# First version of a raw-Bass DLRM tower: table gather, three CIN layers pipelined across tiles of 64 samples, and the top MLP

A Trainium2 kernel in raw Bass, reviewed for correctness before it was run.

## The reference

~~~python
import numpy as np
import jax
import jax.numpy as jnp
def _softmax(x, axis=-1):
    return jax.nn.softmax(x, axis=axis)
def _gelu(x):
    return jax.nn.gelu(x, approximate=True)
def _silu(x):
    return jax.nn.silu(x)
def _sigmoid(x):
    return jax.nn.sigmoid(x)
def _layernorm(x, axis=-1, eps=1e-05):
    m = jnp.mean(x, axis=axis, keepdims=True)
    v = jnp.var(x, axis=axis, keepdims=True)
    return (x - m) / jnp.sqrt(v + eps)
def _scatter_add(tgt, idx, src, axis=0):
    return tgt.at[idx].add(src)
def _segment_sum(src, seg, n):
    return jax.ops.segment_sum(src, seg, n)
kernel_name = 'mk_dlrm_tower_d1_rec_r8_7016a3'
def setup_inputs(seed: int=0):
    np.random.seed(seed)
    _w = jnp.asarray
    def _rec_inputs():
        import jax
        import jax.numpy as jnp
        _tk = jax.random.key(seed)
        dense_ctx = jax.random.normal(jax.random.fold_in(_tk, 190), (1024, 16), jnp.float32)
        ids = jnp.stack([jax.random.randint(jax.random.fold_in(_tk, 200 + f), (1024,), 0, v, jnp.int32) for f, v in enumerate([1250, 1000, 12500, 1250, 125000, 12500, 1250, 1250, 1250, 1250, 1000, 1250, 1000, 125000, 1000, 125000, 1250, 1250, 12500, 125000, 12500, 12500, 1250, 1000, 1250, 1000, 1250, 125000, 12500, 1000, 1000, 1000, 12500, 1250, 1250, 125000, 125000, 1250, 1000])], axis=1)
        tbl_0 = 0.05 * jax.random.normal(jax.random.fold_in(_tk, 500 + 0), (1250, 16), jnp.float32)
        tbl_1 = 0.05 * jax.random.normal(jax.random.fold_in(_tk, 500 + 1), (1000, 16), jnp.float32)
        tbl_2 = 0.05 * jax.random.normal(jax.random.fold_in(_tk, 500 + 2), (12500, 16), jnp.float32)
        tbl_3 = 0.05 * jax.random.normal(jax.random.fold_in(_tk, 500 + 3), (1250, 16), jnp.float32)
        tbl_4 = 0.05 * jax.random.normal(jax.random.fold_in(_tk, 500 + 4), (125000, 16), jnp.float32)
        tbl_5 = 0.05 * jax.random.normal(jax.random.fold_in(_tk, 500 + 5), (12500, 16), jnp.float32)
        tbl_6 = 0.05 * jax.random.normal(jax.random.fold_in(_tk, 500 + 6), (1250, 16), jnp.float32)
        tbl_7 = 0.05 * jax.random.normal(jax.random.fold_in(_tk, 500 + 7), (1250, 16), jnp.float32)
        tbl_8 = 0.05 * jax.random.normal(jax.random.fold_in(_tk, 500 + 8), (1250, 16), jnp.float32)
        tbl_9 = 0.05 * jax.random.normal(jax.random.fold_in(_tk, 500 + 9), (1250, 16), jnp.float32)
        tbl_10 = 0.05 * jax.random.normal(jax.random.fold_in(_tk, 500 + 10), (1000, 16), jnp.float32)
        tbl_11 = 0.05 * jax.random.normal(jax.random.fold_in(_tk, 500 + 11), (1250, 16), jnp.float32)
        tbl_12 = 0.05 * jax.random.normal(jax.random.fold_in(_tk, 500 + 12), (1000, 16), jnp.float32)
        tbl_13 = 0.05 * jax.random.normal(jax.random.fold_in(_tk, 500 + 13), (125000, 16), jnp.float32)
        tbl_14 = 0.05 * jax.random.normal(jax.random.fold_in(_tk, 500 + 14), (1000, 16), jnp.float32)
        tbl_15 = 0.05 * jax.random.normal(jax.random.fold_in(_tk, 500 + 15), (125000, 16), jnp.float32)
        tbl_16 = 0.05 * jax.random.normal(jax.random.fold_in(_tk, 500 + 16), (1250, 16), jnp.float32)
        tbl_17 = 0.05 * jax.random.normal(jax.random.fold_in(_tk, 500 + 17), (1250, 16), jnp.float32)
        tbl_18 = 0.05 * jax.random.normal(jax.random.fold_in(_tk, 500 + 18), (12500, 16), jnp.float32)
        tbl_19 = 0.05 * jax.random.normal(jax.random.fold_in(_tk, 500 + 19), (125000, 16), jnp.float32)
        tbl_20 = 0.05 * jax.random.normal(jax.random.fold_in(_tk, 500 + 20), (12500, 16), jnp.float32)
        tbl_21 = 0.05 * jax.random.normal(jax.random.fold_in(_tk, 500 + 21), (12500, 16), jnp.float32)
        tbl_22 = 0.05 * jax.random.normal(jax.random.fold_in(_tk, 500 + 22), (1250, 16), jnp.float32)
        tbl_23 = 0.05 * jax.random.normal(jax.random.fold_in(_tk, 500 + 23), (1000, 16), jnp.float32)
        tbl_24 = 0.05 * jax.random.normal(jax.random.fold_in(_tk, 500 + 24), (1250, 16), jnp.float32)
        tbl_25 = 0.05 * jax.random.normal(jax.random.fold_in(_tk, 500 + 25), (1000, 16), jnp.float32)
        tbl_26 = 0.05 * jax.random.normal(jax.random.fold_in(_tk, 500 + 26), (1250, 16), jnp.float32)
        tbl_27 = 0.05 * jax.random.normal(jax.random.fold_in(_tk, 500 + 27), (125000, 16), jnp.float32)
        tbl_28 = 0.05 * jax.random.normal(jax.random.fold_in(_tk, 500 + 28), (12500, 16), jnp.float32)
        tbl_29 = 0.05 * jax.random.normal(jax.random.fold_in(_tk, 500 + 29), (1000, 16), jnp.float32)
        tbl_30 = 0.05 * jax.random.normal(jax.random.fold_in(_tk, 500 + 30), (1000, 16), jnp.float32)
        tbl_31 = 0.05 * jax.random.normal(jax.random.fold_in(_tk, 500 + 31), (1000, 16), jnp.float32)
        tbl_32 = 0.05 * jax.random.normal(jax.random.fold_in(_tk, 500 + 32), (12500, 16), jnp.float32)
        tbl_33 = 0.05 * jax.random.normal(jax.random.fold_in(_tk, 500 + 33), (1250, 16), jnp.float32)
        tbl_34 = 0.05 * jax.random.normal(jax.random.fold_in(_tk, 500 + 34), (1250, 16), jnp.float32)
        tbl_35 = 0.05 * jax.random.normal(jax.random.fold_in(_tk, 500 + 35), (125000, 16), jnp.float32)
        tbl_36 = 0.05 * jax.random.normal(jax.random.fold_in(_tk, 500 + 36), (125000, 16), jnp.float32)
        tbl_37 = 0.05 * jax.random.normal(jax.random.fold_in(_tk, 500 + 37), (1250, 16), jnp.float32)
        tbl_38 = 0.05 * jax.random.normal(jax.random.fold_in(_tk, 500 + 38), (1000, 16), jnp.float32)
        _rk = jax.random.fold_in(_tk, 7)
        W_top1 = 0.0606339 * jax.random.normal(jax.random.fold_in(_tk, 801), (272, 512), jnp.float32)
        W_top2 = 0.0441942 * jax.random.normal(jax.random.fold_in(_tk, 802), (512, 256), jnp.float32)
        W_top3 = 0.0625 * jax.random.normal(jax.random.fold_in(_tk, 803), (256, 1), jnp.float32)
        b_top1 = jnp.zeros((512,), jnp.float32)
        b_top2 = jnp.zeros((256,), jnp.float32)
        return (dense_ctx, ids, tbl_0, tbl_1, tbl_2, tbl_3, tbl_4, tbl_5, tbl_6, tbl_7, tbl_8, tbl_9, tbl_10, tbl_11, tbl_12, tbl_13, tbl_14, tbl_15, tbl_16, tbl_17, tbl_18, tbl_19, tbl_20, tbl_21, tbl_22, tbl_23, tbl_24, tbl_25, tbl_26, tbl_27, tbl_28, tbl_29, tbl_30, tbl_31, tbl_32, tbl_33, tbl_34, tbl_35, tbl_36, tbl_37, tbl_38, W_top1, b_top1, W_top2, b_top2, W_top3)
    dense_ctx, ids, tbl_0, tbl_1, tbl_2, tbl_3, tbl_4, tbl_5, tbl_6, tbl_7, tbl_8, tbl_9, tbl_10, tbl_11, tbl_12, tbl_13, tbl_14, tbl_15, tbl_16, tbl_17, tbl_18, tbl_19, tbl_20, tbl_21, tbl_22, tbl_23, tbl_24, tbl_25, tbl_26, tbl_27, tbl_28, tbl_29, tbl_30, tbl_31, tbl_32, tbl_33, tbl_34, tbl_35, tbl_36, tbl_37, tbl_38, W_top1, b_top1, W_top2, b_top2, W_top3 = _rec_inputs()
    def _L0_rec_setup():
        import jax, jax.numpy as jnp
        import numpy as np
        B, F0, D = (256, 39, 16)
        LAYER_SIZES = [128, 128, 128]
        key = jax.random.key(seed)
        ks = jax.random.split(key, 1 + 2 * len(LAYER_SIZES))
        inputs = jax.random.normal(ks[0], (B, F0, D), dtype=jnp.float32)
        out = {'inputs': inputs}
        field_nums = [F0]
        for i, size in enumerate(LAYER_SIZES):
            fk = field_nums[-1]
            fan_in = F0 * fk
            scale = np.sqrt(2.0 / (fan_in + size)).astype(np.float32)
            out[f'w{i}'] = jax.random.normal(ks[1 + 2 * i], (F0, fk, size), dtype=jnp.float32) * scale
            out[f'b{i}'] = jnp.zeros((size,), dtype=jnp.float32)
            field_nums.append(size // 2)
        return out
    _L0_rec_all = _L0_rec_setup()
    _L0_rec_in = {k: v for k, v in _L0_rec_all.items() if k in ('w0', 'w1', 'w2', 'b0', 'b1', 'b2')}
    del _L0_rec_all
    return {'dense_ctx': dense_ctx, 'ids': ids, 'tbl_0': tbl_0, 'tbl_1': tbl_1, 'tbl_2': tbl_2, 'tbl_3': tbl_3, 'tbl_4': tbl_4, 'tbl_5': tbl_5, 'tbl_6': tbl_6, 'tbl_7': tbl_7, 'tbl_8': tbl_8, 'tbl_9': tbl_9, 'tbl_10': tbl_10, 'tbl_11': tbl_11, 'tbl_12': tbl_12, 'tbl_13': tbl_13, 'tbl_14': tbl_14, 'tbl_15': tbl_15, 'tbl_16': tbl_16, 'tbl_17': tbl_17, 'tbl_18': tbl_18, 'tbl_19': tbl_19, 'tbl_20': tbl_20, 'tbl_21': tbl_21, 'tbl_22': tbl_22, 'tbl_23': tbl_23, 'tbl_24': tbl_24, 'tbl_25': tbl_25, 'tbl_26': tbl_26, 'tbl_27': tbl_27, 'tbl_28': tbl_28, 'tbl_29': tbl_29, 'tbl_30': tbl_30, 'tbl_31': tbl_31, 'tbl_32': tbl_32, 'tbl_33': tbl_33, 'tbl_34': tbl_34, 'tbl_35': tbl_35, 'tbl_36': tbl_36, 'tbl_37': tbl_37, 'tbl_38': tbl_38, 'W_top1': W_top1, 'b_top1': b_top1, 'W_top2': W_top2, 'b_top2': b_top2, 'W_top3': W_top3, 'L0_rec_w0': _L0_rec_in['w0'], 'L0_rec_w1': _L0_rec_in['w1'], 'L0_rec_w2': _L0_rec_in['w2'], 'L0_rec_b0': _L0_rec_in['b0'], 'L0_rec_b1': _L0_rec_in['b1'], 'L0_rec_b2': _L0_rec_in['b2']}
def reference(dense_ctx, ids, tbl_0, tbl_1, tbl_2, tbl_3, tbl_4, tbl_5, tbl_6, tbl_7, tbl_8, tbl_9, tbl_10, tbl_11, tbl_12, tbl_13, tbl_14, tbl_15, tbl_16, tbl_17, tbl_18, tbl_19, tbl_20, tbl_21, tbl_22, tbl_23, tbl_24, tbl_25, tbl_26, tbl_27, tbl_28, tbl_29, tbl_30, tbl_31, tbl_32, tbl_33, tbl_34, tbl_35, tbl_36, tbl_37, tbl_38, W_top1, b_top1, W_top2, b_top2, W_top3, L0_rec_w0, L0_rec_w1, L0_rec_w2, L0_rec_b0, L0_rec_b1, L0_rec_b2):
    import jax
    import jax.numpy as jnp
    def _L0_rec_ref(inputs, w0, w1, w2, b0, b1, b2):
        import jax, jax.numpy as jnp
        import numpy as np
        B, F0, D = (256, 39, 16)
        LAYER_SIZES = [128, 128, 128]
        x0 = inputs
        xk = inputs
        params = [(w0, b0), (w1, b1), (w2, b2)]
        n_layers = len(params)
        direct = []
        for idx, (W, b) in enumerate(params):
            z = jnp.einsum('bhd,bkd,hks->bsd', x0, xk, W) + b[None, :, None]
            z = jax.nn.relu(z)
            if idx != n_layers - 1:
                half = z.shape[1] // 2
                xk = z[:, :half, :]
                direct.append(z[:, half:, :])
            else:
                direct.append(z)
        logit = jnp.sum(jnp.concatenate(direct, axis=1), axis=-1)
        return logit
    e = jnp.stack([tbl_0[ids[:, 0]], tbl_1[ids[:, 1]], tbl_2[ids[:, 2]], tbl_3[ids[:, 3]], tbl_4[ids[:, 4]], tbl_5[ids[:, 5]], tbl_6[ids[:, 6]], tbl_7[ids[:, 7]], tbl_8[ids[:, 8]], tbl_9[ids[:, 9]], tbl_10[ids[:, 10]], tbl_11[ids[:, 11]], tbl_12[ids[:, 12]], tbl_13[ids[:, 13]], tbl_14[ids[:, 14]], tbl_15[ids[:, 15]], tbl_16[ids[:, 16]], tbl_17[ids[:, 17]], tbl_18[ids[:, 18]], tbl_19[ids[:, 19]], tbl_20[ids[:, 20]], tbl_21[ids[:, 21]], tbl_22[ids[:, 22]], tbl_23[ids[:, 23]], tbl_24[ids[:, 24]], tbl_25[ids[:, 25]], tbl_26[ids[:, 26]], tbl_27[ids[:, 27]], tbl_28[ids[:, 28]], tbl_29[ids[:, 29]], tbl_30[ids[:, 30]], tbl_31[ids[:, 31]], tbl_32[ids[:, 32]], tbl_33[ids[:, 33]], tbl_34[ids[:, 34]], tbl_35[ids[:, 35]], tbl_36[ids[:, 36]], tbl_37[ids[:, 37]], tbl_38[ids[:, 38]]], axis=1)
    z = _L0_rec_ref(e, L0_rec_w0, L0_rec_w1, L0_rec_w2, L0_rec_b0, L0_rec_b1, L0_rec_b2)
    z = z.reshape(z.shape[0], -1)
    h = jnp.concatenate([z, dense_ctx], axis=1)
    h = jnp.maximum(h @ W_top1 + b_top1, 0.0)
    h = jnp.maximum(h @ W_top2 + b_top2, 0.0)
    y = h @ W_top3
    return y
_drawn_inputs = setup_inputs
def setup_inputs(seed=0):
    import zlib
    import numpy as np
    out = dict(_drawn_inputs(seed))
    spreads = {'b_top1': (0.0, 2.0),
     'b_top2': (0.0, 2.0),
     'L0_rec_b0': (0.0, 0.34),
     'L0_rec_b1': (0.0, 0.535),
     'L0_rec_b2': (0.0, 0.8)}
    factors = {'tbl_0': 8.0,
     'tbl_1': 8.0,
     'tbl_2': 8.0,
     'tbl_3': 8.0,
     'tbl_4': 8.0,
     'tbl_5': 8.0,
     'tbl_6': 8.0,
     'tbl_7': 8.0,
     'tbl_8': 8.0,
     'tbl_9': 8.0,
     'tbl_10': 8.0,
     'tbl_11': 8.0,
     'tbl_12': 8.0,
     'tbl_13': 8.0,
     'tbl_14': 8.0,
     'tbl_15': 8.0,
     'tbl_16': 8.0,
     'tbl_17': 8.0,
     'tbl_18': 8.0,
     'tbl_19': 8.0,
     'tbl_20': 8.0,
     'tbl_21': 8.0,
     'tbl_22': 8.0,
     'tbl_23': 8.0,
     'tbl_24': 8.0,
     'tbl_25': 8.0,
     'tbl_26': 8.0,
     'tbl_27': 8.0,
     'tbl_28': 8.0,
     'tbl_29': 8.0,
     'tbl_30': 8.0,
     'tbl_31': 8.0,
     'tbl_32': 8.0,
     'tbl_33': 8.0,
     'tbl_34': 8.0,
     'tbl_35': 8.0,
     'tbl_36': 8.0,
     'tbl_37': 8.0,
     'tbl_38': 8.0,
     'L0_rec_w0': 8.0,
     'L0_rec_w1': 6.24,
     'L0_rec_w2': 4.552,
     'dense_ctx': 8.0}
    for name, (base, spread) in spreads.items():
        noise = np.random.default_rng([zlib.crc32(name.encode()), seed]).standard_normal(out[name].shape)
        drawn = base * np.exp(spread * noise) if base else spread * noise
        out[name] = jnp.asarray(drawn.astype(out[name].dtype))
    for name, factor in factors.items():
        out[name] = (out[name] * factor).astype(out[name].dtype)
    return out
~~~

## The kernel

A first version; none has passed the check yet.

The kernel gathers 39 embeddings per sample into a doubled DRAM scratch. It then forms the CIN outer products on VectorE and contracts them on TensorE, tile by tile. Layer 0 uses the symmetry of the pair products: it stores 20 rotations of the fields instead of 39 and adds the two weight halves on chip. Layer 2 of one tile is interleaved with layers 0 and 1 of the next, with a three-slot product ring and hand-written semaphores, and the MLP runs over the whole batch at the end in reused SBUF.

~~~python
from contextlib import ExitStack
import concourse.bass as bass
from concourse import mybir
F32 = mybir.dt.float32
I32 = mybir.dt.int32
ALU = mybir.AluOpType
ACT = mybir.ActivationFunctionType
AX_X = mybir.AxisListType.X
P = 128
FIELDS = 39
DIM = 16
BATCH = 1024
SIZE = 128
HALF = SIZE // 2
TILE = 1024
SAMPLES = TILE // DIM
TILES = BATCH // SAMPLES
BANK = 512
NB = TILE // BANK
GROUPS = P // FIELDS
GP = GROUPS * FIELDS
SLOTS = -(-SAMPLES // GROUPS)
LAST_SLOTS = SAMPLES - (GROUPS - 1) * SLOTS
ROTATIONS = FIELDS // 2 + 1
C0 = -(-ROTATIONS // GROUPS)
C0_ROWS = [FIELDS * min(GROUPS, ROTATIONS - GROUPS * c) for c in range(C0)]
C1 = -(-FIELDS // 2)
C1_ROWS = [HALF * min(2, FIELDS - 2 * c) for c in range(C1)]
PAIR = 2
PAIRS0 = -(-C0 // PAIR)
PAIRS1 = -(-C1 // PAIR)
PAIRS_TILE = PAIRS0 + 2 * PAIRS1
RING = 3
SPREAD = 4
SPREADS = -(-C1 // SPREAD)
PREP = PAIRS0 + PAIRS1
assert PAIRS_TILE % RING == 0
H1 = 512
H2 = 256
CTX = 16
M1 = H1 // P
M2 = H2 // P
NH = BATCH // BANK
def tower(nc, table, ids, offsets, ctx_t, w0a, w0b, w1, w2, b0, b1, b2, wt1, bt1, wt2, bt2, wt3, out):
    with ExitStack() as ctx:
        def sb(name, shape, dt=F32):
            return ctx.enter_context(nc.sbuf_tensor(name, shape, dt))
        def sem(name):
            return ctx.enter_context(nc.semaphore(name))
        x0_dram = nc.dram_tensor("x0_rows", [TILES, 2 * FIELDS, TILE], F32, kind="Internal").ap()
        ids_sb = sb("ids_sb", [GP, TILES * SLOTS], I32)
        offsets_sb = sb("offsets_sb", [GP, SLOTS], I32)
        rows_sb = sb("rows_sb", [GP, SLOTS], I32)
        gathered = sb("gathered", [GP, SLOTS * DIM])
        x0_rep = sb("x0_rep", [GP, TILE])
        x0_rot = sb("x0_rot", [GP, C0, TILE])
        x0_spread = sb("x0_spread", [P, C1, TILE])
        prod = sb("prod", [P, RING, PAIR, TILE])
        x1 = sb("x1", [P, TILE])
        x2 = sb("x2", [P, TILE])
        direct01 = sb("direct01", [P, TILE])
        direct2 = sb("direct2", [P, TILE])
        w0_sb = sb("w0_sb", [GP, C0, SIZE])
        w0b_sb = sb("w0b_sb", [GP, C0, SIZE])
        w1_sb = sb("w1_sb", [P, C1, SIZE])
        w2_sb = sb("w2_sb", [P, C1, SIZE])
        b0_sb = sb("b0_sb", [P, 1])
        b1_sb = sb("b1_sb", [P, 1])
        b2_sb = sb("b2_sb", [P, 1])
        z = sb("z", [P, 2, BATCH])
        ctx_sb = sb("ctx_sb", [CTX, BATCH])
        wt1_sb = sb("wt1_sb", [P, 2, H1])
        wt1c_sb = sb("wt1c_sb", [CTX, H1])
        wt2_sb = sb("wt2_sb", [P, M1, H2])
        wt3_sb = sb("wt3_sb", [P, M2])
        bt1_sb = sb("bt1_sb", [P, M1])
        bt2_sb = sb("bt2_sb", [P, M2])
        h1 = x0_spread[:, 0:M1, :]
        h2 = x0_spread[:, M1:M1 + M2, :]
        y = x0_spread[0:1, M1 + M2, :]
        ps = ctx.enter_context(nc.psum_tensor("ps", [P, 8, BANK], F32))
        ps0, ps1, ps2 = (ps[:, NB * i:NB * i + NB, :] for i in range(3))
        ids_loaded = sem("ids_loaded")
        rows_ready = sem("rows_ready")
        rows_seen = sem("rows_seen")
        tile_gathered = sem("tile_gathered")
        x0_written = sem("x0_written")
        rep_loaded = sem("rep_loaded")
        rot_loaded = sem("rot_loaded")
        spread_loaded = [sem(f"spread_loaded{i}") for i in range(SPREADS)]
        w0_zeroed = sem("w0_zeroed")
        w0_loaded = sem("w0_loaded")
        w0_ready = sem("w0_ready")
        w1_loaded = sem("w1_loaded")
        w2_loaded = sem("w2_loaded")
        biases_loaded = sem("biases_loaded")
        top_loaded = sem("top_loaded")
        prod_ready = sem("prod_ready")
        prod_used = sem("prod_used")
        x1_ready = sem("x1_ready")
        x2_ready = sem("x2_ready")
        direct0_ready = sem("direct0_ready")
        direct1_ready = sem("direct1_ready")
        direct2_ready = sem("direct2_ready")
        sum01_done = sem("sum01_done")
        sum2_done = sem("sum2_done")
        h1_done = sem("h1_done")
        h1_ready = sem("h1_ready")
        h2_done = sem("h2_done")
        h2_ready = sem("h2_ready")
        y_done = sem("y_done")
        y_ready = sem("y_ready")
        out_written = sem("out_written")
        def end0(tile):
            return PREP + (tile - 1) * PAIRS_TILE + PAIRS0
        def end1(tile):
            return PREP + tile * PAIRS_TILE
        def end2(tile):
            return end0(tile + 1) + PAIRS1
        block = ctx.enter_context(nc.Block())
        @block.gpsimd
        def _(pool):
            pool.wait_ge(ids_loaded, 32)
            def gather_tile(t):
                nc.gpsimd.tensor_tensor(rows_sb[:], ids_sb[:, bass.ds(t * SLOTS, SLOTS)], offsets_sb[:],
                                        ALU.add).then_inc(rows_ready, 1)
                pool.wait_ge(rows_ready, t + 1)
                pool.sem_inc(rows_seen, 1)
                for j in range(SLOTS):
                    nc.gpsimd.indirect_dma_start(
                        gathered[:, DIM * j:DIM * (j + 1)], None, table[:, :],
                        bass.IndirectOffsetOnAxis(ap=rows_sb[:, j:j + 1], axis=0),
                    ).then_inc(tile_gathered, 16)
                pool.wait_ge(tile_gathered, 16 * SLOTS * (t + 1))
                for r in range(GROUPS):
                    n = DIM * (SLOTS if r < GROUPS - 1 else LAST_SLOTS)
                    src = gathered[FIELDS * r:FIELDS * (r + 1), 0:n]
                    for twice in range(2):
                        dst = bass.AP(tensor=x0_dram.tensor,
                                      offset=t * (2 * FIELDS * TILE) + (twice * FIELDS * TILE + r * SLOTS * DIM),
                                      ap=[[TILE, FIELDS], [1, n]])
                        pool.dma_start(dst, src).then_inc(x0_written, 16)
                pool.wait_ge(x0_written, 16 * 2 * GROUPS * (t + 1))
            with pool.Fori(0, TILES) as t:
                gather_tile(t)
        @block.sync
        def _(sp):
            sp.dma_start(ids_sb[:], ids).then_inc(ids_loaded, 16)
            sp.dma_start(offsets_sb[:], offsets).then_inc(ids_loaded, 16)
            for g in range(GROUPS):
                n = -(-(ROTATIONS - g) // GROUPS)
                rows = slice(FIELDS * g, FIELDS * (g + 1))
                sp.dma_start(w0_sb[rows, 0:n, :], w0a[g::GROUPS].rearrange("c i s -> i c s")).then_inc(w0_loaded, 16)
            sp.wait_ge(w0_zeroed, 1)
            for g in range(GROUPS):
                n = -(-(ROTATIONS - g) // GROUPS)
                rows = slice(FIELDS * g, FIELDS * (g + 1))
                first = 1 if g == 0 else 0
                sp.dma_start(w0b_sb[rows, first:n, :],
                             w0b[g + GROUPS * first::GROUPS].rearrange("c i s -> i c s")).then_inc(w0_loaded, 16)
            def x0_rows(t, first, pattern):
                return bass.AP(tensor=x0_dram.tensor, offset=t * (2 * FIELDS * TILE) + first * TILE, ap=pattern)
            def load_rotations(t):
                sp.wait_ge(x0_written, 16 * 2 * GROUPS * (t + 1))
                for g in range(GROUPS):
                    rows = slice(FIELDS * g, FIELDS * (g + 1))
                    n = -(-(ROTATIONS - g) // GROUPS)
                    sp.dma_start(x0_rep[rows, :], x0_rows(t, 0, [[TILE, FIELDS], [1, TILE]])).then_inc(rep_loaded, 16)
                    sp.dma_start(x0_rot[rows, 0:n, :],
                                 x0_rows(t, g, [[TILE, FIELDS], [GROUPS * TILE, n], [1, TILE]])).then_inc(rot_loaded, 16)
            def load_spread(t, i):
                c = SPREAD * i
                for g in range(2):
                    n = min(SPREAD, (FIELDS - g + 1) // 2 - c)
                    sp.dma_start(x0_spread[HALF * g:HALF * (g + 1), c:c + n, :],
                                 x0_rows(t, 2 * c + g, [[0, HALF], [2 * TILE, n], [1, TILE]])
                                 ).then_inc(spread_loaded[i], 16)
            load_rotations(0)
            for i in range(SPREADS):
                load_spread(0, i)
                if i == 0:
                    sp.dma_start(w1_sb[:, 0:C1 - 1, :],
                                 w1[0:(C1 - 1) * P, :].rearrange("(c p) s -> p c s", p=P)).then_inc(w1_loaded, 16)
                    sp.dma_start(w1_sb[0:HALF, C1 - 1, :], w1[(C1 - 1) * P:, :]).then_inc(w1_loaded, 16)
                    for b, b_sb in ((b0, b0_sb), (b1, b1_sb), (b2, b2_sb)):
                        sp.dma_start(b_sb[:], b.rearrange("(s a) -> s a", a=1)).then_inc(biases_loaded, 16)
            sp.dma_start(w2_sb[:, 0:C1 - 1, :],
                         w2[0:(C1 - 1) * P, :].rearrange("(c p) s -> p c s", p=P)).then_inc(w2_loaded, 16)
            sp.dma_start(w2_sb[0:HALF, C1 - 1, :], w2[(C1 - 1) * P:, :]).then_inc(w2_loaded, 16)
            for dst, src in ((ctx_sb[:], ctx_t),
                             (wt1_sb[:], wt1[0:2 * P, :].rearrange("(c p) n -> p c n", p=P)),
                             (wt1c_sb[:], wt1[2 * P:, :]),
                             (wt2_sb[:], wt2.rearrange("(c p) n -> p c n", p=P)),
                             (wt3_sb[:], wt3), (bt1_sb[:], bt1), (bt2_sb[:], bt2)):
                sp.dma_start(dst, src).then_inc(top_loaded, 16)
            with sp.Fori(0, TILES - 1) as t:
                sp.wait_ge(prod_ready, end1(t) - PAIRS1)
                load_rotations(t + 1)
                for i in range(SPREADS):
                    sp.wait_ge(prod_ready, end0(t + 1) + min(SPREAD // PAIR * (i + 1), PAIRS1))
                    load_spread(t + 1, i)
            sp.wait_ge(y_ready, NH)
            sp.dma_start(out.rearrange("b a -> a b"), y).then_inc(out_written, 16)
            sp.wait_ge(out_written, 16)
        @block.vector
        def _(dve):
            nc.vector.memset(w0b_sb[:, 0, :], 0.0).then_inc(w0_zeroed, 1)
            dve.wait_ge(w0_loaded, 16 * 2 * GROUPS)
            nc.vector.tensor_tensor(w0_sb[:, 0:C0 - 1, :], w0_sb[:, 0:C0 - 1, :], w0b_sb[:, 0:C0 - 1, :],
                                    ALU.add).then_inc(w0_ready, 1)
            rows = C0_ROWS[C0 - 1]
            nc.vector.tensor_tensor(w0_sb[0:rows, C0 - 1, :], w0_sb[0:rows, C0 - 1, :], w0b_sb[0:rows, C0 - 1, :],
                                    ALU.add).then_inc(w0_ready, 1)
            def runs(chunk_rows, pair):
                cs = list(range(PAIR * pair, min(PAIR * pair + PAIR, len(chunk_rows))))
                if len({chunk_rows[c] for c in cs}) == 1:
                    return [(0, cs[0], len(cs), chunk_rows[cs[0]])]
                return [(k, c, 1, chunk_rows[c]) for k, c in enumerate(cs)]
            def products(slot, pair, chunk_rows, left, right):
                for k, c, n, rows in runs(chunk_rows, pair):
                    last = nc.vector.tensor_tensor(prod[0:rows, slot, k:k + n, :], left(rows, c, n),
                                                   right(rows, c, n), ALU.mult)
                last.then_inc(prod_ready, 1)
            def same(x):
                return lambda rows, c, n: x[0:rows, :].unsqueeze(1).to_broadcast([rows, n, TILE])
            def chunks_of(x):
                return lambda rows, c, n: x[0:rows, c:c + n, :]
            def layer0(t, at, count):
                dve.wait_ge(rep_loaded, 16 * GROUPS * (t + 1))
                dve.wait_ge(rot_loaded, 16 * GROUPS * (t + 1))
                for q in range(PAIRS0):
                    if at + q >= RING:
                        dve.wait_ge(prod_used, count + (q + 1 - RING))
                    products((at + q) % RING, q, C0_ROWS, same(x0_rep), chunks_of(x0_rot))
            def layer12(t, at, count, x, after):
                for q in range(PAIRS1):
                    if x is x1 and PAIR * q % SPREAD == 0:
                        dve.wait_ge(spread_loaded[PAIR * q // SPREAD], 32 * (t + 1))
                    if at + q >= RING:
                        dve.wait_ge(prod_used, count + (q + 1 - RING))
                    products((at + q) % RING, q, C1_ROWS, chunks_of(x0_spread), same(x))
                    if q == 1:
                        after()
            def sum_dims(z_out, src):
                return nc.vector.tensor_reduce(z_out, src.rearrange("p (b d) -> p b d", d=DIM), AX_X, ALU.add)
            def sum01(t):
                dve.wait_ge(direct0_ready, t + 1)
                dve.wait_ge(direct1_ready, t + 1)
                sum_dims(z[:, 0, bass.ds(t * SAMPLES, SAMPLES)], direct01[:, :]).then_inc(sum01_done, 1)
            def sum2(t):
                dve.wait_ge(direct2_ready, t + 1)
                sum_dims(z[:, 1, bass.ds(t * SAMPLES, SAMPLES)], direct2[:, :]).then_inc(sum2_done, 1)
            layer0(0, 0, 0)
            dve.wait_ge(x1_ready, 2)
            layer12(0, PAIRS0, PAIRS0, x1, lambda: None)
            with dve.Fori(0, TILES - 1) as t:
                at = PREP
                layer0(t + 1, at, t * PAIRS_TILE + at)
                dve.wait_ge(x2_ready, 2 * (t + 1))
                at += PAIRS0
                layer12(t, at, t * PAIRS_TILE + at, x2, lambda: sum01(t))
                dve.wait_ge(x1_ready, 2 * (t + 2))
                at += PAIRS1
                layer12(t + 1, at, t * PAIRS_TILE + at, x1, lambda: sum2(t))
            last = TILES - 1
            dve.wait_ge(x2_ready, 2 * TILES)
            layer12(last, PREP + last * PAIRS_TILE, PREP + last * PAIRS_TILE, x2, lambda: sum01(last))
            sum2(last)
            for n in range(NH):
                dve.wait_ge(y_done, n + 1)
                nc.vector.tensor_copy(y[:, BANK * n:BANK * (n + 1)], ps[0:1, n, :]).then_inc(y_ready, 1)
        @block.tensor
        def _(pe):
            def layer(at, count, chunk_rows, w, out_ps):
                for q in range(-(-len(chunk_rows) // PAIR)):
                    pe.wait_ge(prod_ready, count + (q + 1))
                    for k in range(PAIR):
                        c = PAIR * q + k
                        if c >= len(chunk_rows):
                            continue
                        rows = chunk_rows[c]
                        for n in range(NB):
                            mm = nc.tensor.matmul(out_ps[:, n, :], w[0:rows, c, :],
                                                  prod[0:rows, (at + q) % RING, k, BANK * n:BANK * (n + 1)],
                                                  start=(c == 0), stop=(c == len(chunk_rows) - 1))
                    mm.then_inc(prod_used, 1)
            pe.wait_ge(w0_ready, 2)
            layer(0, 0, C0_ROWS, w0_sb, ps0)
            pe.wait_ge(w1_loaded, 32)
            layer(PAIRS0, PAIRS0, C1_ROWS, w1_sb, ps1)
            pe.wait_ge(w2_loaded, 32)
            with pe.Fori(0, TILES - 1) as t:
                at = PREP
                pe.wait_ge(direct0_ready, t + 1)
                layer(at, t * PAIRS_TILE + at, C0_ROWS, w0_sb, ps0)
                at += PAIRS0
                pe.wait_ge(direct2_ready, t)
                layer(at, t * PAIRS_TILE + at, C1_ROWS, w2_sb, ps2)
                at += PAIRS1
                pe.wait_ge(direct1_ready, t + 1)
                layer(at, t * PAIRS_TILE + at, C1_ROWS, w1_sb, ps1)
            pe.wait_ge(direct2_ready, TILES - 1)
            at = PREP + (TILES - 1) * PAIRS_TILE
            layer(at, at, C1_ROWS, w2_sb, ps2)
            pe.wait_ge(top_loaded, 16 * 7)
            pe.wait_ge(direct2_ready, TILES)
            pe.wait_ge(sum01_done, TILES)
            pe.wait_ge(sum2_done, TILES)
            for n in range(NH):
                cols = slice(BANK * n, BANK * (n + 1))
                for m in range(M1):
                    outs = slice(P * m, P * (m + 1))
                    nc.tensor.matmul(ps[:, M1 * n + m, :], wt1_sb[:, 0, outs], z[:, 0, cols], start=True, stop=False)
                    nc.tensor.matmul(ps[:, M1 * n + m, :], wt1_sb[:, 1, outs], z[:, 1, cols], start=False, stop=False)
                    nc.tensor.matmul(ps[:, M1 * n + m, :], wt1c_sb[:, outs], ctx_sb[:, cols],
                                     start=False, stop=True).then_inc(h1_done, 1)
            for n in range(NH):
                for m in range(M2):
                    pe.wait_ge(h1_ready, M1 * (n + 1))
                    for c in range(M1):
                        mm = nc.tensor.matmul(ps[:, M1 * n + m, :], wt2_sb[:, c, P * m:P * (m + 1)],
                                              h1[:, c, BANK * n:BANK * (n + 1)], start=(c == 0), stop=(c == M1 - 1))
                    mm.then_inc(h2_done, 1)
            for n in range(NH):
                pe.wait_ge(h2_ready, M2 * (n + 1))
                for c in range(M2):
                    mm = nc.tensor.matmul(ps[0:1, n, :], wt3_sb[:, c:c + 1], h2[:, c, BANK * n:BANK * (n + 1)],
                                          start=(c == 0), stop=(c == M2 - 1))
                mm.then_inc(y_done, 1)
        @block.scalar
        def _(act):
            def relu(dst, src, bias):
                return nc.scalar.activation(dst, src, ACT.Relu, bias=bias)
            def flat(out_ps, rows):
                return out_ps[rows, :, :].rearrange("p n c -> p (n c)")
            LOW, HIGH = slice(0, HALF), slice(HALF, SIZE)
            def split_outputs(t, end, out_ps, bias, x, x_ready, direct, direct_ready):
                act.wait_ge(prod_used, end)
                for half in (LOW, HIGH):
                    relu(x[half, :], flat(out_ps, LOW), bias[LOW, :]).then_inc(x_ready, 1)
                act.wait_ge(sum01_done, t)
                relu(direct, flat(out_ps, HIGH), bias[HIGH, :]).then_inc(direct_ready, 1)
            def outputs0(t, end):
                split_outputs(t, end, ps0, b0_sb, x1, x1_ready, direct01[LOW, :], direct0_ready)
            def outputs1(t):
                split_outputs(t, end1(t), ps1, b1_sb, x2, x2_ready, direct01[HIGH, :], direct1_ready)
            def outputs2(t, end):
                act.wait_ge(prod_used, end)
                act.wait_ge(sum2_done, t)
                relu(direct2[:, :], flat(ps2, slice(0, P)), b2_sb[:, :]).then_inc(direct2_ready, 1)
            act.wait_ge(biases_loaded, 16 * 3)
            outputs0(0, PAIRS0)
            outputs1(0)
            with act.Fori(0, TILES - 1) as t:
                outputs0(t + 1, end0(t + 1))
                outputs2(t, end2(t))
                outputs1(t + 1)
            outputs2(TILES - 1, end1(TILES - 1) + PAIRS1)
            act.wait_ge(top_loaded, 16 * 7)
            for n in range(NH):
                for m in range(M1):
                    act.wait_ge(h1_done, M1 * n + m + 1)
                    relu(h1[:, m, BANK * n:BANK * (n + 1)], ps[:, M1 * n + m, :], bt1_sb[:, m:m + 1]).then_inc(h1_ready, 1)
            for n in range(NH):
                for m in range(M2):
                    act.wait_ge(h2_done, M2 * n + m + 1)
                    relu(h2[:, m, BANK * n:BANK * (n + 1)], ps[:, M1 * n + m, :], bt2_sb[:, m:m + 1]).then_inc(h2_ready, 1)
def kernel(**inputs):
    import numpy as np
    import concourse.bacc as bacc
    from concourse.bass_utils import run_bass_kernel_spmd
    a = {k: np.asarray(v) for k, v in inputs.items()}
    tables = [a[f"tbl_{f}"] for f in range(FIELDS)]
    starts = np.cumsum([0] + [t.shape[0] for t in tables[:-1]]).astype(np.int32)
    sample = np.minimum(np.arange(GROUPS)[:, None] * SLOTS + np.arange(SLOTS)[None, :], SAMPLES - 1)
    ids = a["ids"].reshape(TILES, SAMPLES, FIELDS)[:, sample, :]
    ids = ids.transpose(1, 3, 0, 2).reshape(GP, TILES * SLOTS)
    offsets = np.broadcast_to(np.tile(starts, GROUPS)[:, None], (GP, SLOTS))
    i = np.arange(FIELDS)[None, :]
    k = (i + np.arange(ROTATIONS)[:, None]) % FIELDS
    w0 = a["L0_rec_w0"]
    host = {
        "table": np.concatenate(tables, axis=0),
        "ids": ids, "offsets": offsets,
        "ctx_t": a["dense_ctx"].T,
        "w0a": w0[i, k], "w0b": w0[k, i],
        "w1": a["L0_rec_w1"].reshape(FIELDS * HALF, SIZE),
        "w2": a["L0_rec_w2"].reshape(FIELDS * HALF, SIZE),
        "b0": a["L0_rec_b0"], "b1": a["L0_rec_b1"], "b2": a["L0_rec_b2"],
        "wt1": a["W_top1"], "bt1": a["b_top1"].reshape(M1, P).T,
        "wt2": a["W_top2"], "bt2": a["b_top2"].reshape(M2, P).T,
        "wt3": a["W_top3"].reshape(M2, P).T,
    }
    host = {k_: np.ascontiguousarray(v) for k_, v in host.items()}
    nc = bacc.Bacc("TRN2", target_bir_lowering=False, num_devices=1)
    args = [nc.dram_tensor(k_, v.shape, mybir.dt.from_np(v.dtype), kind="ExternalInput").ap() for k_, v in host.items()]
    args.append(nc.dram_tensor("out", (BATCH, 1), F32, kind="ExternalOutput").ap())
    tower(nc, *args)
    result = run_bass_kernel_spmd(nc, [host], core_ids=[0])
    return result.results[0]["out"]
~~~

## The check

The check is the build for the chip, then a run in the instruction-level simulator with its race detector on. The run must end, and the outputs must be finite and agree with the reference within bounds. The ways it can end:

A. it passes
B. a data race: two accesses to the same memory (SBUF, PSUM or DRAM) that nothing orders, a PSUM bank conflict among them
C. a semaphore race: a wait that different increments can meet, or an increment or clear that is not ordered with a wait and can change what the wait sees
D. deadlock or hang: instructions wait on each other for ever, whether the build finds the cycle, the simulator stops, or the run times out
E. NaN or inf turns up in an output or on the way
F. wrong values: finite, but they differ from the reference by more than the check allows
G. a read of memory that was never written or still holds another tile's data, or an access out of bounds
H. the build refuses the kernel: no space, an operand or instruction that the hardware rules do not allow, or a check of the builder such as low-precision accumulation
I. the chip stops the program with an error

## The review, before the run

**Constants.** C0 = 7 (rows 117 six times, then 78), C1 = 20 (128 nineteen times, then 64), PAIRS0 = 4, PAIRS1 = 10, 24 pairs per tile, PREP = 14.

**Product ring.** Pair n may overwrite its slot once `prod_used` reaches n-2, which is `count + (q + 1 - RING)`. Since 24 % 3 = 0, the static slot `(at + q) % RING` matches on every trip. PE and DVE use the same order: L0(0), L1(0), then L0(t+1), L2(t), L1(t+1), then L2(15). That totals 14 + 15·24 + 10 = 384. The thresholds end0(t+1) = 24t+18, end2(t) = 24t+28 and end1(t+1) = 24t+38 agree with it.

**PSUM.** ps0, ps1 and ps2 hold banks 0-1, 2-3 and 4-5.
- PE reuses each after `direct0_ready` t+1, `direct2_ready` t or `direct1_ready` t+1. Each is incremented by the last ACT read of that region.
- In the MLP, h2 banks wait for `h1_ready` 4(n+1). The y banks 0 and 1 wait for `h2_ready`, and the DVE copy reads a bank that PE is not writing.
- `start=(c == 0)` opens one group per bank, so no group clears another.

**x1, x2, direct.**
- ACT overwrites x1 after PE consumed L0(t+1), which DVE produced after its last read of x1 for tile t. x2 follows the same argument.
- direct01 is guarded by `sum01_done` and direct2 by `sum2_done`.
- The waits give no cycle. sum01(t) needs outputs0(t) and outputs1(t), which need only sum01(t-1). sum2(t) needs outputs2(t), whose L2 products DVE has already issued.

**x0 buffers.**
- The reload of x0_rep and x0_rot waits for `prod_ready` 24t+4, at or past the end of L0(t).
- Spread group i waits for end0(t+1)+2(i+1), exactly its last L2(t) reader.
- DVE waits for 32 per tile on each group semaphore and 48 on the rotation semaphores. The next DMAs are issued only after those waits passed.

**Gather.**
- Pool waits for its own add, for all 22 gathers (`16 * SLOTS * (t + 1)`) and for all six scratch writes before the next trip. rows_sb and gathered are therefore never rewritten in flight, and no partial DMA count is awaited.
- `rows_seen` has no waiter and is harmless.
- The int32 add stays below 2^24.

**Initialisation.**
- w0b slot 0 is zeroed before the DMA fills partitions 39-116, ordered by `w0_zeroed`.
- x0_rot and w0 chunk 6 above row 78, and spread chunk 19 above row 64, are unwritten. `C0_ROWS` and `C1_ROWS` keep them unread.
- The `runs` split covers the unequal pair 9. Its first instruction has no increment and relies on in-order completion on DVE, as the matmuls do on PE.

**Layout.**
- Rotation r = g+3c reads row i+r ≤ 57 of 78. With 39 fields, rotations 1-19 cover each unordered pair once, and rotation 0 has weight w0a alone.
- Spread partition 64g+k, chunk c matches row 128c+64g+k of w1 and w2.
- Columns are sample·16+d, so the reduce yields the z columns. z chunks 0 and 1 and ctx match the rows of W_top1.

**Space and rules.**
- SBUF comes to about 208,860 bytes per partition. The Trainium skill (SBUF page) leaves about 208 KiB, or 212,992, so some 4 KB remain.
- PSUM uses all eight banks. Engine operands start at partition 0 or 64, and matmul N is 512.
- h1, h2 and y reuse x0_spread only after `sum2_done` 16 reached PE, so every reader is finished.

**Numerics.** Everything is fp32. Apart from layer 0, which adds the two weight halves first, only the summation order changes.

**Least trust.** The register expressions: `bass.AP` with an offset built from the loop variable, stepped slices `w0a[g::GROUPS]`, and waits on expressions of t. A builder rule could refuse one of these. The next doubt is how strictly the race detector reads one increment covering several earlier instructions of the same engine.

A 0.66, B 0.07, C 0.04, D 0.04, E 0.01, F 0.04, G 0.02, H 0.11, I 0.01.

Forecast: A

## The result

The version passed the check.

## Why

The version passed on its only run shown, and no run with a wait removed is given. What follows is read from the code; every slip named is not run.

**Product ring.** PE frees pairs in the order in which DVE makes them: 14 in the prologue, 24 on each of 15 trips, 10 at the end, 384 in all. DVE waits for `prod_used` at `count + (q + 1 - RING)`, so pair n is written only after pair n-3, the previous user of its slot, is consumed. The slot index `(at + q) % RING` holds no loop variable. It stays right because 24 % 3 = 0, which `assert PAIRS_TILE % RING == 0` guards. A wait one count lower would let DVE overwrite products that PE still reads.

**x0_spread reload.** Group i holds chunks 4i to 4i+3, which pairs 2i and 2i+1 read. `end0(t + 1) + min(SPREAD // PAIR * (i + 1), PAIRS1)` gives 24t+18+2(i+1), exactly the second pair's count in layer 2 of tile t. With `i` for `i + 1`, the DMA would race with those reads. The new data is awaited at 32 per tile on a semaphore per group, which is both DMAs in full.

**PSUM reuse.** PE rewrites ps0 after `pe.wait_ge(direct0_ready, t + 1)`. That counts only the third relu on ps0; the first two raise `x1_ready`. DVE waited for `x1_ready` at 2(t+1) before the layer 1 products of tile t, and PE waited for those products, so the two earlier reads are ordered as well. For ps1, `x2_ready` and the layer 2 products do the same. ps2 has one read and `direct2_ready`.

**No cycle around the sums.** In code order, DVE calls sum01(t) after the second pair of layer 2 of tile t, and sum2(t) after the second pair of layer 1 of tile t+1; the last tile's sum2 follows its whole layer 2. When sum2(t) waits for `direct2_ready`, all ten layer 2 pairs have been issued, so PE and ACT can finish. Calling sum2(t) after the second pair of its own layer 2 would deadlock: ACT waits for 24t+28 in `prod_used`, and DVE would not issue the remaining pairs.

**Gather.** Pool waits for 22 gathers and six scratch writes per trip, both in full, before it touches `rows_sb` or `gathered` again. Each tile has its own region of `x0_rows`, so Pool may run ahead of SP.

**Unwritten bytes.** Chunk 6 of the layer 0 buffers holds 78 rows and chunk 19 of the spread holds 64. `C0_ROWS` and `C1_ROWS` bound every product and matmul, and `runs` splits the one unequal pair. A full-height product there would have read bytes that were never written. The slot of `w0b_sb` that belongs to rotation 0 is zeroed, and `w0_zeroed` orders that before the DMA.

**Values.** Rotations 1 to 19 of 39 fields meet each unordered pair once. The weight is `w0[i, k]` plus `w0[k, i]`, and rotation 0 gets the first alone. Adding the second there too would double the diagonal terms.

**Final MLP.** `h1`, `h2` and `y` lie in `x0_spread`. PE first waits for `direct2_ready` and `sum2_done` at 16, which imply that all 384 pairs are consumed. SBUF totals 208,860 bytes per partition.

The evidence does not show which waits are strictly needed, or how large the numerical margin was. The pass shows that register-based offsets and waits were accepted here, and that one increment covering DVE's earlier product of the split pair was accepted too.

## On a chip

No chip run is shown, so timing and the real DMA and engine interleavings stay open. One dependence to watch is the split pair, where a single `prod_ready` increment covers two VectorE products. The Trainium skill's PSUM page calls the VectorE queue strict FIFO and says that engine-attached updates fire on completion, while its VectorE page warns that program order alone does not make a same-engine read-after-write safe; the code contains no such unguarded read that was found.

## The review in hindsight

The forecast A was right. It rested on working the main reuse thresholds out in numbers: `prod_used` at n-2, 24t+4 for the rotation reload, and 24t+18+2(i+1) for the spread. The waits around `sum01` and `sum2` were followed as well, though "need only sum01(t-1)" leaves out ACT's own order, in which `outputs2(t-1)` comes before `outputs1(t)`; DVE has passed sum2(t-1) before it reaches sum01(t), so that path gives no cycle either.

One step was thinner than it looked. On PSUM the review says that each semaphore "is incremented by the last ACT read of that region" and stops there. Two earlier relus read ps0 and raise `x1_ready` instead, so that sentence alone leans on ACT finishing in order. The chain through DVE's wait for `x1_ready` and PE's wait for `prod_ready` closes it without that assumption.

The largest chance given to a failure, 0.11 for a refused build, rested on register expressions such as the `bass.AP` offset, and the build accepted them.

## What to carry to other kernels

In a hand-synchronised pipeline, write each reuse wait as a total count, find the last reader of those bytes, and compare the two for a general trip as well as for the prologue and the tail. When a buffer has readers on several engines, trace an ordering chain for each engine, not only for the last reader. For DMAs that share a semaphore, check that each wait asks for the full sum of the increments up to the last DMA it needs, and that no later DMA on it can start before those increments have landed; the Trainium skill's DMA page explains that partial counts do not tell which bytes have landed.
